# A change to a kernel

A Trainium2 kernel in raw Bass. Each change is traced through the code before it is run; then its result is given, and at the end why.

## The inputs

From the reference program:

~~~python
kernel_name = 'mk_xattn_ffn_d1_seqx_r4_db7af0'
~~~

The reference program's inputs, by name, type and shape:

~~~text
x: float32 [8, 256, 256]
ctx_1024: float32 [8, 77, 256]
itok_BxS_0_1023: int32 [8, 256]
itok_BxS2_0_2047: int32 [8, 77]
L0_xattn_q1_w: float32 [256, 256]
L0_xattn_q2_w: float32 [256, 256]
L0_xattn_kv1_w: float32 [512, 256]
L0_xattn_kv2_w: float32 [512, 256]
L0_xattn_proj_w: float32 [256, 256]
L0_xattn_proj_b: float32 [256]
L0_xattn_norm_w: float32 [256]
L0_xattn_lambda_1: float32 [1, 16, 1, 1]
L0_xattn_lambda_2: float32 [1, 16, 1, 1]
L0_ffn_gate_w: float32 [8, 256]
L0_ffn_gate_up_proj: float32 [8, 2048, 256]
L0_ffn_down_proj: float32 [8, 256, 1024]
~~~

## The kernel

This version passes the check below. Parts that the changes do not touch are left out, as marked.

~~~python
from contextlib import ExitStack
import numpy as np
import concourse.bass as bass
from concourse import mybir
F32 = mybir.dt.float32
BF16 = mybir.dt.bfloat16
F16 = mybir.dt.float16
I32 = mybir.dt.int32
U32 = mybir.dt.uint32
ALU = mybir.AluOpType
ACT = mybir.ActivationFunctionType
AX = mybir.AxisListType
P = 128
B, S, D = 8, 256, 256
SK = 77
H, HD = 16, 16
E, FF = 8, 1024
T = B * S
TT = T // P
TPB = S // P
KC = D // P
FC = FF // P
CAP = 512
SUB = CAP // P
NS = (2 * T + E * (CAP - 1)) // CAP
NTP = NS * SUB
# ... lines 27 to 31 left out
KW = BG * SK
W1N, W2N = KC * 2 * FF, FC * D
EW = 2 * (W1N + W2N)
# ... lines 35 to 38 left out
ATT = [*range(EARLY * NCH), E * NCH - 2, E * NCH - 1]
LATE = [(n, half * CH // 2) for n in range(EARLY * NCH, E * NCH - 2) for half in range(2)]
LSTG = 4
UNITS = (2, 10, 1, 1, 2, 1)
NU = sum(UNITS)
FILL = [FC * s + c for s, chunks in enumerate(((3, 4, 5, 6), (3,), (1, 3, 5, 6, 7), (1, 3, 5, 6, 7), (1, 2, 3, 5, 6, 7), (1, 2, 3, 5, 6, 7))) for c in chunks]
FILL_HI = [k - 1 if k >= 2 * FC and k % FC == 1 else k for k in FILL]
# ... lines 46 to 51 stand in the diff
        def sb(name, shape, dt):
            return ctx.enter_context(nc.sbuf_tensor(name, shape, dt))
        def sem(name):
            return ctx.enter_context(nc.semaphore(name))
        WE = sb("WE", [P, E, EW], BF16)
        FB = sb("FB", [P, 26624 // 2], BF16)
        identf = sb("identf", [P, P], F32)
        ident = identf[:, :].bitcast(BF16).rearrange("p (n two) -> p n two", two=2)[:, :, 1]
        slot_tok = sb("slot_tok", [P, NTP], I32)
        slot_w = sb("slot_w", [P, NTP], F32)
        slot_at = sb("slot_at", [1, 2 * NS], I32)
        def carver(flat, limit):
            at = [0]
            def take(n, dt=F32, parts=P):
                size = n * (2 if dt in (BF16, F16) else 4) // 2
                size += size % 2
                v = flat[0:parts, at[0]:at[0] + size]
                at[0] += size
                assert at[0] <= limit, (at[0], limit)
# ... lines 71 to 77 left out
        qst = [big(H * S, BF16).rearrange("p (h q) -> p h q", h=H) for _ in range(2)]
        kst = [big(H * 2 * SK, BF16).rearrange("p (h n) -> p h n", h=H) for _ in range(2)]
        VWP = H * VW + 16
        vp = big(B * VWP).rearrange("p (b n) -> p b n", b=B)
        wq_sb = big(KC * 2 * D).rearrange("p (k n) -> p k n", k=KC)
        bias_bc = big(D)
# ... lines 84 to 89 left out
        x2 = big(TPB * D).rearrange("p (t n) -> p t n", t=TPB)
        xmid = big(TPB * D).rearrange("p (t n) -> p t n", t=TPB)
        x2s = big(TPB * 2 * D, BF16).rearrange("p (t s n) -> p t s n", t=TPB, s=2)
        ql = big(4 * S, BF16).rearrange("p (m n) -> p m n", m=4)
        pj_sb = big(KC * D).rearrange("p (k n) -> p k n", k=KC)
        ots = big(4 * 512).rearrange("p (g n) -> p g n", g=4)
        xa = big(TPB * D).rearrange("p (t n) -> p t n", t=TPB)
        xd = big(TPB * D).rearrange("p (t n) -> p t n", t=TPB)
        mT = big(S, BF16)
        o_ab = big(TPB * 2 * D).rearrange("p (t a n) -> p t a n", t=TPB, a=2)
# ... lines 100 to 107 left out
        xn = att(TPB * D).rearrange("p (t n) -> p t n", t=TPB)
        xnT = att(KC * S).rearrange("p (k n) -> p k n", k=KC)
        qh = att(4 * S, BF16).rearrange("p (m n) -> p m n", m=4)
        wk_sb = setup(KC * 2 * D).rearrange("p (k n) -> p k n", k=KC)
        wv_sb = setup(KC * D).rearrange("p (k n) -> p k n", k=KC)
        ctx_sb = setup(KC * B * SK).rearrange("p (k n) -> p k n", k=KC)
        kh = [setup(4 * KW, BF16).rearrange("p (m n) -> p m n", m=4) for _ in range(2)]
        kl = [setup(4 * KW, BF16).rearrange("p (m n) -> p m n", m=4) for _ in range(2)]
        after = carver(tail, 2 * W1N)
        oT, x2T, sq_junk = after(KC * P), after(KC * P), after(D)
        split = [after(2 * CH, BF16).rearrange("p (s n) -> p s n", s=2) for _ in range(2)]
# ... lines 119 to 121 left out
        r_pad = after(NTP)
# ... lines 123 to 132 left out
        here = tables(2 * TT * NTP, F16).rearrange("p (g n j) -> p g n j", n=NTP, j=JL)
        rtab = rt(2 * TT * 3 * NTP, F16).rearrange("p (g k n j) -> p g k n j", k=3, n=NTP, j=JL)
# ... lines 135 to 137 left out
        r_oh = [te(rt(TT * E)) for _ in range(2)]
        r_tot, r_inc, r_slot, r_part = (et(rt(TT * E)) for _ in range(4))
# ... lines 140 to 145 left out
        r_m1, r_m2, r_top, r_diff, r_exp = (sm(TT) for _ in range(5))
# ... lines 147 to 149 left out
        r_tile, r_pos = (sm(2 * TT, F16).rearrange("p (g j) -> p g j", j=JL) for _ in range(2))
        r_sli, r_tilei, r_posi = sm(2 * TT, I32), sm(2 * TT, I32), sm(2 * TT, I32)
        r_nt, r_end, r_start, r_base, r_inv, r_size, r_gap, r_last = (rt(E) for _ in range(8))
        r_sizei = rt(E, I32)
        r_tab = rt(2 * NTP).rearrange("p (k n) -> p k n", k=2)
        r_free = rt(NTP)
        r_exf, r_lenf = rt(NS), rt(NS)
        r_past, r_here, r_left = (rt(NS * E).rearrange("p (i e) -> p i e", e=E) for _ in range(3))
        ffb = carver(FB[:, :], 13312)
        xg = [ffb(2 * D, BF16) for _ in range(2)]
        xgT = [ffb(4 * CAP, BF16).rearrange("p (c n) -> p c n", c=4) for _ in range(2)]
# ... lines 161 to 167 stand in the diff
        stage = [FB[:, 3072 + 2 * CH * n:3072 + 2 * CH * (n + 1)].bitcast(F32) for n in range(STG)]
        logits = FB[:, 7168:7168 + 2 * TT * E].bitcast(F32).rearrange("p (t e) -> p t e", t=TT)
        banks = ctx.enter_context(nc.psum_tensor("bank", [P, 8, 512], F32))
        bank = [banks[:, i, :] for i in range(8)]
        sc_bank, st_bank, v_bank, ot_bank = bank[0:2], bank[2:4], bank[4:6], bank[4]
        k_bank = [bank[0:4], [*bank[4:6], *bank[2:4]]]
        A5, A6, A7 = bank[5], bank[6], bank[7]
        up_bank, turn_bank = [bank[0:2], bank[2:4]], bank[7]
        first_bank = bank[6], bank[7], bank[5], bank[0]
        def turned_bank(n):
            return turn_bank if n < 2 * NS - 1 else bank[0]
        def y_bank(s, kc):
            return bank[4 + (KC * s + kc) % 3]
# ... lines 181 to 183 left out
        xs = nc.dram_tensor("x_parts", [T + SUB * P, 2 * D], BF16, kind="Internal").ap()
# ... lines 185 to 266 left out
        sil_ready = sem("sil_ready")
        h_ready = sem("h_ready")
        hi_ready = sem("hi_ready")
        lo_ready = sem("lo_ready")
        d_mm = sem("d_mm")
# ... lines 272 to 277 stand in the diff
        qst_in = [[sem(f"qst_in{p}{half}") for half in range(2)] for p in range(2)]
        xm_out = [sem(f"xm_out{p}") for p in range(2)]
        x2_out = [sem(f"x2_out{p}") for p in range(2)]
        stage_in = [sem(f"stage_in{p}") for p in range(STG)]
        split_out = sem("split_out")
        parked_in = sem("parked_in")
        late_in = [sem(f"late_in{p}") for p in range(LSTG)]
        late_hi = sem("late_hi")
        neg_ready = sem("neg_ready")
        diff_mm = sem("diff_mm")
        diff_ready = sem("diff_ready")
        late_lo = sem("late_lo")
        y_out = [sem(f"y_out{p}") for p in range(2)]
        xg_in = [sem(f"xg_in{p}") for p in range(2)]
        xg_first = [sem(f"xg_first{p}") for p in range(2)]
        block = ctx.enter_context(nc.Block())
        PE_PLAN = (
            ("DT", 0, -1), ("S", 2, 0), ("SC", 2, 1), ("S", 3, 0), ("X2", 0, -2), ("SC", 3, 1), ("S", 4, 0), ("S", 5, 0), ("PV", 0, 0),
            ("OT", 0, -1), ("S", 6, 0), ("S", 7, 0), ("SC", 4, 1), ("SC", 5, 1), ("DT", 1, -1), ("PJ", 0, -1), ("SC", 6, 1), ("S", 8, 0),
            ("S", 9, 0), ("SC", 7, 1), ("PV", 1, 0), ("XT", 0, 3), ("LG", 0, -2), ("SC", 8, 1), ("SC", 9, 1), ("X2", 1, -2), ("S", 10, 0),
            ("S", 11, 0), ("SC", 10, 1), ("Q", 0, 3), ("SC", 11, 1), ("OT", 1, -1), ("S", 12, 0), ("PV", 2, 0), ("S", 13, 0), ("PJ", 1, -1),
# ... lines 299 to 329 left out
        def steps(plan, end=None):
            rest = []
            for b in range(B + 3):
                for kind, i, ahead in plan:
                    if FIRST.get(kind, 0) <= b + ahead < B:
                        if end is None or b < B:
# ... lines 336 to 338 left out
            assert end is None or sorted(rest) == sorted(end)
            for kind, n in end or ():
                yield kind, n % TPB, n // TPB
        def keys_written(engine):
            engine.wait_ge(kd_out[0], 16 * 4)
            engine.wait_ge(kd_again, 16 * 2)
            engine.wait_ge(kd_out[1], 16 * 6)
# ... lines 346 to 357 left out
        def parts(n):
            _, o, apart = piece(ATT[n])
# ... lines 360 to 363 left out
        def late_parts(j):
            n, at = LATE[j]
            _, o, apart = piece(n)
            return [WE[:, n // NCH, x + at:x + at + CH // 2] for x in (o, o + apart)]
        def x2T_of(n):
            return oT if n == TT - 1 else x2T
# ... lines 370 to 376 stand in the diff
                if b > 1:
                    sp.wait_ge(xn_ready, 2 * b if b > 2 else 2)
                sp.dma_start(xd if b == 1 else xa, x[b * S:(b + 1) * S, :].rearrange("(t p) n -> p t n", p=P)).then_inc(x1_in if b == 1 else xa_in, 16)
            load_x(0)
            for k in range(KC):
# ... lines 382 to 398 left out
            def load_late(j):
                n, at = LATE[j]
                if j < LSTG:
                    sp.wait_ge(pv_mm, H * B)
                elif j < LSTG + NU:
# ... lines 404 to 406 left out
                if j == NU:
                    sp.wait_ge(xgt_mm, SUB)
                sp.dma_start(late_stage[j % LSTG], piece(n)[0][:, at:at + CH // 2]).then_inc(late_in[j % LSTG], 16)
            def stack_out(dst, r, parts, a, done):
                rows = dst[a, r * HD:(r + 1) * HD].rearrange("d (j half) n -> j d (half n)", half=2)
                src = parts[:, 2 * a:2 * a + 2, :].rearrange("p m n -> p (m n)")
                sp.dma_start(rows, src).then_inc(done, 16)
            def queries_out(b, a):
                if b >= 2:
                    for half in range(2):
                        sp.wait_ge(qst_in[b % 2][half], 32 * (b // 2))
# ... lines 418 to 423 left out
            def keys_in(b, half):
                heads = slice(half * H // 2, (half + 1) * H // 2)
                if b >= 2:
                    sp.wait_ge(st_mm, H * (b - 2) + (half + 1) * H // 2)
                for a in range(2):
                    n = b % BG * SK
                    sp.dma_start(kst[b % 2][64 * a:64 * a + 3 * HD, heads, a * SK:(a + 1) * SK],
                                 kd[b // BG][a, :, heads, n:n + SK]).then_inc(kst_in[b % 2][half], 16)
            def queries_in(b, half):
                heads = slice(half * H // 2, (half + 1) * H // 2)
                sp.wait_ge(qd_out, 96 * (b + 1))
                for a in range(2):
                    sp.dma_start(qst[b % 2][64 * a:64 * a + QROWS, heads, :], qd[b % 2][a, :, heads, :]).then_inc(qst_in[b % 2][half], 16)
# ... lines 437 to 459 left out
            for half in range(2):
                queries_in(0, half)
# ... lines 462 to 472 left out
            for half in range(2):
                keys_in(1, half)
            for n in range(STG, SPLIT_FIRST + STG):
                load_piece(n)
            for half in range(2):
                queries_in(1, half)
            load_x(3)
            sp.wait_ge(zero_ready, 1)
            for i in range(SUB):
# ... lines 482 to 484 left out
            for kind, i, b in steps(SP_PLAN):
# ... lines 486 to 509 left out
                if kind == "W" and piece_of(b, i) is not None and piece_of(b, i) >= SPLIT_FIRST + STG:
                    load_piece(piece_of(b, i))
            for n in range(EARLY * NCH, len(ATT)):
                park_piece(n)
            def turn_tile(s, i):
                c = SUB * s + i
                sp.wait_ge(xg_in[c % 2], 16 * (c // 2))
# ... lines 517 to 522 stand in the diff
                sp.dma_start(WE[:, E - 1, 2 * W1N:EW], wd).then_inc(parked_in, 16)
            due = [FILL[j - NU - LSTG] if j >= NU + LSTG else 0 for j in range(len(LATE))]
            for j in range(LSTG, NU):
                load_late(j)
            for s in range(NS - 1):
                for half in range(2):
                    if s == E - 2 and half == 1:
# ... lines 530 to 535 stand in the diff
        @block.gpsimd
        def _(pool):
            pool_count = [0]
            def step(ins, n=pool_count):
                ins.then_inc(pool_step, 1)
# ... lines 541 to 546 left out
            def lo_part(n, quarter):
# ... lines 548 to 550 left out
                nc.gpsimd.tensor_tensor(lo[:, c], stage[n % STG][:, c], hi[:, c], ALU.subtract).then_inc(w_lo, 1)
            def routing_constants():
# ... lines 553 to 558 left out
                nc.gpsimd.iota(r_pad.rearrange("p (s i) -> p s i", i=SUB), [[0, NS], [P, SUB]], base=T + 1, channel_multiplier=1, allow_small_or_imprecise_dtypes=True).then_inc(rconst_ready, 1)
# ... lines 560 to 566 left out
            def add_epsilon(w, t, src, src_sem, k, mul, eps, done):
                pool.wait_ge(src_sem, k + 1)
                nc.gpsimd.tensor_scalar(veps[:, w, t:t + 1], src, mul, eps, ALU.mult, ALU.add).then_inc(done, 1)
# ... lines 570 to 596 left out
            for kind, i, b in steps(POOL_PLAN):
# ... lines 598 to 600 left out
                if kind == "RM":
                    add_epsilon(2, i, sumsq[:, i:i + 1], ss_ready, TPB * b + i, 1.0 / D, 1e-6, rms_var)
# ... lines 603 to 606 left out
                if kind == "L" and piece_of(b, i // 4) is not None:
# ... lines 608 to 612 left out
            def gather(c):
                if c in (4, 5):
                    pool.wait_ge(xgt_mm, c - 3)
                if c >= 6:
                    pool.wait_ge(xg_turned[c % 2], 16 * (c // 2 - 2))
                pool.indirect_dma_start(out=gathered(c), out_offset=None, in_=xs,
                                        in_offset=bass.IndirectOffsetOnAxis(ap=slot_tok[:, c:c + 1].bitcast(U32), axis=0),
                                        ).then_inc((xg_first if 2 <= c < 4 else xg_in)[c % 2], 16)
            def scatter(c):
                pool.wait_ge(y_ready, c + 1)
                if c >= SUB and c % SUB == 0:
                    for p in range(2):
                        pool.wait_ge(y_out[p], 8 * c)
                pool.indirect_dma_start(out=out, out_offset=bass.IndirectOffsetOnAxis(ap=slot_tok[:, c:c + 1].bitcast(U32), axis=0),
                                        in_=result_tile(c), in_offset=None, compute_op=ALU.add).then_inc(y_out[c % 2], 16)
            for c in range(SUB + 2):
                gather(c)
            for s in range(NS):
                if s + 1 < NS:
                    gather(SUB * (s + 1) + 2)
                    gather(SUB * (s + 1) + 3)
                if s > 0:
                    scatter(SUB * (s - 1))
                    scatter(SUB * (s - 1) + 1)
                if s + 2 < NS:
                    gather(SUB * (s + 2))
                    gather(SUB * (s + 2) + 1)
                if s > 0:
                    scatter(SUB * (s - 1) + 2)
                    scatter(SUB * (s - 1) + 3)
            for i in range(SUB):
                scatter(SUB * (NS - 1) + i)
            for p in range(2):
                pool.wait_ge(y_out[p], 8 * NTP)
        @block.scalar
        def _(act):
            def hi_part(n):
                act.wait_ge(stage_in[n % STG], 16 * (n // STG + 1))
                if n == EARLY * NCH:
                    act.wait_ge(v_ready, B)
                    keys_written(act)
                nc.scalar.activation(parts(n)[0], stage[n % STG], ACT.Copy).then_inc(w_hi, 1)
            def xnT_copy(b):
# ... lines 656 to 658 left out
                nc.scalar.activation(xnT.rearrange("p k n -> p (k n)"), A6[:, :], ACT.Copy).then_inc(xnT_ready, 1)
            def q_hi(b, a):
# ... lines 661 to 663 left out
                nc.scalar.activation(qh[:, 2 * a:2 * a + 2, :].rearrange("p m n -> p (m n)"), (A6, A7)[a][:, :], ACT.Copy).then_inc(qh_ready, 1)
            def mt_copy(b):
# ... lines 666 to 668 left out
                nc.scalar.activation(mT[0:64, :], A6[0:64, 0:S // 2].bitcast(BF16), ACT.Copy).then_inc(mT_ready, 1)
# ... lines 670 to 675 left out
            def ots_copy(b, g):
# ... lines 677 to 679 left out
                nc.scalar.activation(ots[:, g, :], ot_bank[:, :], ACT.Copy).then_inc(ots_ready, 1)
# ... lines 681 to 685 left out
            def oT_copy(n):
# ... lines 687 to 689 left out
                nc.scalar.activation(oT, bank[bank_no("OT", n)][:, 0:KC * P], ACT.Copy).then_inc(oT_ready, 1)
            def x2_hi(b, i):
# ... lines 692 to 694 left out
                nc.scalar.activation(x2s[:, i, 0, :], x2[:, i, :], ACT.Copy).then_inc(x2h_ready, 1)
            def x2T_copy(n):
# ... lines 697 to 699 left out
                elif n > 0:
                    act.wait_ge(lg_mm, n)
                nc.scalar.activation(x2T_of(n), bank[bank_no("X2", n)][:, 0:KC * P], ACT.Copy).then_inc(x2T_ready, 1)
            def keys_hi(n, m):
                act.wait_ge(kv_mm, 4 * n + m + 1)
                nc.scalar.activation(kh[n][:, m, :], k_bank[n][m][:, 0:KW], ACT.Copy, scale=SCALE).then_inc(kh_ready, 1)
            def values(b):
# ... lines 707 to 710 left out
                nc.scalar.activation(v, v_bank[b % 2][0:SK, 0:D].rearrange("p (h d) -> p h d", h=H), ACT.Copy).then_inc(v_ready, 1)
# ... lines 712 to 718 left out
            for a in range(2):
                rows = slice(64 * a, 64 * a + 2 * HD), slice(64 * a + 2 * HD, 64 * a + 3 * HD)
                for to, r in zip(rows, (2 * HD, HD)):
                    act.dma_start(kst[0][to, :, a * SK:(a + 1) * SK], kd[0][a, 0:r, :, 0:SK]).then_inc(kst_in[0][0], 16)
# ... lines 723 to 745 left out
            def late_hi_part(j):
                act.wait_ge(late_in[j % LSTG], 16 * (j // LSTG + 1))
                nc.scalar.activation(late_parts(j)[0], late_stage[j % LSTG], ACT.Copy).then_inc(late_hi, 1)
            def difference(j):
                act.wait_ge(diff_mm, j + 1)
                nc.scalar.activation(late_parts(j)[1], bank[(3, 4)[j % 2]][:, :], ACT.Copy).then_inc(diff_ready, 1)
            keys_written(act)
            for kind, i, b in steps(ACT_PLAN, ACT_END):
# ... lines 754 to 772 left out
                if kind == "H" and piece_of(b, i) is not None:
                    hi_part(piece_of(b, i))
            def xgT_copy(i):
                act.wait_ge(xgt_mm, i + 1)
                nc.scalar.activation(xgT[0][:, :, i * P:(i + 1) * P], first_bank[i][:, 0:2 * P].bitcast(BF16).rearrange("p (c n) -> p c n", c=4),
                                     ACT.Copy).then_inc(xgT_by_act, 1)
# ... lines 779 to 790 left out
            nc.scalar.activation(sq_junk[:, 0:1], sq_junk[:, 1:2], ACT.Silu)
            def silu(k):
                act.wait_ge(g_mm, k + 1)
                if k >= 2:
                    act.wait_ge(lo_ready, k - 1)
# ... lines 796 to 809 stand in the diff
                    k = FC * s + c
                    if k > 0:
# ... lines 812 to 818 stand in the diff
            yT_copy(NS - 1, 0)
        @block.vector
        def _(dve):
            count = [0]
            def step(ins):
                count[0] += 1
                ins.then_inc(dve_step, 1)
# ... lines 826 to 835 left out
            def ln1_norm(b):
                for t in range(TPB):
# ... lines 838 to 840 left out
                    nc.vector.tensor_scalar(xn[:, t, :], x_of(b)[:, t, :], mv[:, 0, t, 0:1], rstd[:, 0, t:t + 1],
                                            ALU.subtract, ALU.mult).then_inc(xn_ready, 1)
# ... lines 843 to 848 left out
            def keys_lo(n, m):
                dve.wait_ge(kh_ready, 4 * n + m + 1)
                nc.vector.scalar_tensor_tensor(out=kl[n][:, m, :], in0=k_bank[n][m][:, 0:KW], scalar=SCALE, in1=kh[n][:, m, :],
                                               op0=ALU.mult, op1=ALU.subtract).then_inc(kl_ready, 1)
# ... lines 853 to 862 left out
            def q_lo(b, a):
                dve.wait_ge(qh_ready, 2 * b + a + 1)
                m = slice(2 * a, 2 * a + 2)
                nc.vector.tensor_tensor(ql[:, m, :].rearrange("p m n -> p (m n)"), (A6, A7)[a][:, :], qh[:, m, :].rearrange("p m n -> p (m n)"),
                                        ALU.subtract).then_inc(ql_ready, 1)
# ... lines 868 to 873 left out
            def negate(b):
# ... lines 875 to 879 left out
                step(nc.vector.tensor_scalar(hi, src, -1.0, None, ALU.mult))
                nc.vector.scalar_tensor_tensor(out=lo, in0=src, scalar=-1.0, in1=hi,
                                               op0=ALU.mult, op1=ALU.subtract).then_inc(mneg_ready, 1)
# ... lines 883 to 899 left out
            for k in range(KC):
                nc.vector.tensor_scalar(pj_sb[:, k, :], pj_sb[:, k, :], normw[:, k:k + 1], None, ALU.mult).then_inc(pj_ready, 1)
# ... lines 902 to 905 left out
            for kind, i, b in steps(DVE_PLAN, DVE_END):
# ... lines 907 to 917 left out
                if kind == "DV":
                    if n == 0:
                        dve.wait_ge(pads_out, 32 * SUB)
# ... lines 921 to 929 left out
                    nc.vector.tensor_tensor(o_sb[:, i, :], o_ab[:, i, 0, :], o_ab[:, i, 1, :], ALU.add).then_inc(o_ready, 1)
                if kind == "P1":
# ... lines 932 to 936 left out
                    nc.vector.scalar_tensor_tensor(out=xmid[:, i, :], in0=bank[bank_no("PJ", n)][:, 0:D], scalar=rstd[:, 2, i:i + 1], in1=xd[:, i, :],
                                                   op0=ALU.mult, op1=ALU.add).then_inc(xm1_ready, 1)
                if kind == "P2":
                    dve.wait_ge(xm1_ready, n + 1)
                    nc.vector.tensor_tensor(xmid[:, i, :], xmid[:, i, :], bias_bc, ALU.add).then_inc(xm_ready, 1)
# ... lines 942 to 944 left out
                if kind == "N2":
# ... lines 946 to 949 left out
                    nc.vector.tensor_scalar(x2[:, i, :], xmid[:, i, :], mv[:, 1, i, 0:1], rstd[:, 1, i:i + 1],
                                            ALU.subtract, ALU.mult).then_inc(x2_ready, 1)
                if kind == "XL":
                    dve.wait_ge(x2h_ready, n + 1)
                    nc.vector.tensor_tensor(x2s[:, i, 1, :], x2[:, i, :], x2s[:, i, 0, :], ALU.subtract).then_inc(x2l_ready, 1)
                if kind == "LC":
                    if n == TT - 5:
                        keys_written(dve)
                        dve.wait_ge(v_ready, B)
                        nc.vector.tensor_scalar(nident, identf[:, :], -1.0, None, ALU.mult).then_inc(neg_ready, 1)
# ... lines 960 to 971 left out
            for c, m in ((0, r_m1), (1, r_m2)):
                step(nc.vector.tensor_reduce(m, prev, AX.X, ALU.max))
                if c == 1:
                    nc.vector.tensor_tensor(r_diff, r_m2, r_m1, ALU.subtract).then_inc(route_d, 1)
# ... lines 976 to 982 left out
            nc.vector.tensor_tensor(r_mask.rearrange("p e t -> p t e"), r_oh[0], r_oh[1], ALU.add).then_inc(route_m, 1)
# ... lines 984 to 1000 left out
            step(nc.vector.tensor_scalar(r_fits, r_fits, float(NS - E), None, ALU.is_le))
            step(nc.vector.tensor_tensor(r_extra, r_extra, bc(r_fits, E), ALU.mult))
            step(nc.vector.tensor_reduce(r_nt, r_extra.rearrange("p j e -> p e j"), AX.X, ALU.max))
            step(nc.vector.tensor_scalar(r_nt, r_nt, 1.0, None, ALU.add))
            step(nc.vector.tensor_tensor_scan(r_end, r_one8, r_nt, 0.0, ALU.mult, ALU.add))
            step(nc.vector.reciprocal(r_inv, r_nt))
            step(nc.vector.tensor_tensor(r_inv, r_inc[:, :, TT - 1], r_inv, ALU.mult))
            step(nc.vector.tensor_scalar(r_sizei, r_inv, 1.0, float(CAP), ALU.add, ALU.min))
            step(nc.vector.tensor_copy(r_size, r_sizei))
            step(nc.vector.reciprocal(r_inv, r_size))
            step(nc.vector.tensor_tensor(r_start, r_end, r_nt, ALU.subtract))
            step(nc.vector.tensor_scalar(r_base, r_start, float(CAP), None, ALU.mult))
            step(nc.vector.tensor_scalar(r_gap, r_size, -1.0, float(CAP), ALU.mult, ALU.add))
            step(nc.vector.scalar_tensor_tensor(out=r_part, in0=r_slot, scalar=0.25, in1=bc(r_inv, TT), op0=ALU.add, op1=ALU.mult))
            step(nc.vector.tensor_scalar(r_parti, r_part, -0.5, None, ALU.add))
            step(nc.vector.tensor_tensor(r_part, r_parti, bc(r_gap, TT), ALU.mult))
            step(nc.vector.tensor_tensor(r_slot, r_slot, bc(r_base, TT), ALU.add))
            step(nc.vector.tensor_tensor(r_slot, r_slot, r_part, ALU.add))
            for c in range(2):
                step(nc.vector.tensor_tensor(r_key, r_oh[c], r_slot.rearrange("p e t -> p t e"), ALU.mult))
                step(nc.vector.tensor_reduce(r_sl[:, c * TT:(c + 1) * TT], r_key, AX.X, ALU.add))
# ... lines 1022 to 1028 left out
            for q in range(RG):
# ... lines 1030 to 1033 left out
                step(nc.vector.tensor_tensor(here[:, g], r_cols[:, 0:NTP, :].unsqueeze(1).broadcast_to([P, G, NTP, JL]), spread(r_tile, NTP), ALU.is_equal))
                nc.vector.tensor_tensor(oneh[:, g], r_cols.unsqueeze(1).broadcast_to([P, G, P, JL]), spread(r_pos, P), ALU.is_equal).then_inc(route_t, 1)
                nc.vector.tensor_tensor(rtab[:, g, 0], here[:, g], spread(r_toks, NTP), ALU.mult).then_inc(route_t, 1)
            dve.wait_ge(route_mm, 2)
            toks = bank[2][:, 0:NTP]
            step(nc.vector.scalar_tensor_tensor(out=r_free, in0=toks, scalar=0.0, in1=r_pad, op0=ALU.is_equal, op1=ALU.mult))
            nc.vector.scalar_tensor_tensor(out=slot_tok[:, :], in0=toks, scalar=-1.0, in1=r_free, op0=ALU.add, op1=ALU.add).then_inc(idx_ready, 1)
            for q in range(RG):
                g = slice(q * G, (q + 1) * G)
                for k, v in ((1, halves(r_wh)), (2, halves(r_wl))):
                    nc.vector.tensor_tensor(rtab[:, g, k], here[:, g], spread(v, NTP), ALU.mult).then_inc(route_w, 1)
            every = lambda v: v.unsqueeze(1).broadcast_to([P, NS, E])
            slot_no = bc(r_iota[:, 0:NS], E)
            step(nc.vector.tensor_tensor(r_past, slot_no, every(r_end), ALU.is_ge))
            step(nc.vector.tensor_reduce(r_exf, r_past, AX.X, ALU.add))
            step(nc.vector.tensor_scalar(slot_at[:, 0:NS], r_exf[0:1, :], float(E - 1), float(EW), ALU.min, ALU.mult))
            step(nc.vector.tensor_tensor(r_here, slot_no, every(r_start), ALU.is_ge))
            step(nc.vector.tensor_tensor(r_here, r_here, r_past, ALU.subtract))
            step(nc.vector.tensor_tensor(r_last, r_start, r_size, ALU.mult))
            step(nc.vector.tensor_tensor(r_last, r_last, r_inc[:, :, TT - 1], ALU.add))
            step(nc.vector.tensor_tensor(r_left, slot_no, every(r_size), ALU.mult))
            step(nc.vector.tensor_tensor(r_left, every(r_last), r_left, ALU.subtract))
            step(nc.vector.tensor_tensor(r_left, r_left, every(r_size), ALU.min))
            step(nc.vector.tensor_tensor(r_left, r_left, r_here, ALU.mult))
            step(nc.vector.tensor_reduce(r_lenf, r_left, AX.X, ALU.add))
            nc.vector.tensor_scalar(slot_at[:, NS:2 * NS], r_lenf[0:1, :], 1.0, float(CAP), ALU.max, ALU.min).then_inc(slots_ready, 1)
            dve.wait_ge(route_mm, 3)
            step(nc.vector.tensor_copy(r_tab.rearrange("p k n -> p (k n)"), bank[1][:, 0:2 * NTP]))
            nc.vector.tensor_tensor(slot_w[:, :], r_tab[:, 0, :], r_tab[:, 1, :], ALU.add).then_inc(w_ready, 1)
            for i in (1, 3):
                dve.wait_ge(xgt_mm, i + 1)
                nc.vector.tensor_copy(xgT[0][:, :, i * P:(i + 1) * P],
                                      first_bank[i][:, 0:2 * P].bitcast(BF16).rearrange("p (c n) -> p c n", c=4)).then_inc(xgT_by_dve, 1)
            def hidden(k):
                dve.wait_ge(sil_ready, k + 1)
# ... lines 1069 to 1088 stand in the diff
                dve.wait_ge(late_hi, j + 1)
                hi, lo = late_parts(j)
                nc.vector.tensor_tensor(lo, late_stage[j % LSTG], hi, ALU.subtract).then_inc(late_lo, 1)
            for s in range(NS):
                for c in range(FC):
                    k = FC * s + c
# ... lines 1095 to 1103 stand in the diff
                    if s == NS - 1 and c == 4:
                        result(SUB * (s - 1) + 1)
                    if k in FILL:
                        late_lo_part(NU + FILL.index(k))
            hidden_lo(FC * NS - 1)
            yT_copy(NS - 1)
            for c in range(LAST, NTP):
                result(c)
        @block.tensor
        def _(pe):
# ... lines 1114 to 1120 left out
            def transposed_x(b):
                pe.wait_ge(xn_ready, TPB * (b + 1))
                A = bank_for(6, xnT_ready, b + 1)
                for k in range(KC):
                    for t in range(TPB):
                        ins = nc.tensor.transpose(A[:, k * S + t * P:k * S + (t + 1) * P], xn[:, t, k * P:(k + 1) * P], identf[:, :])
                ins.then_inc(xt_mm, 1)
            def queries(b, a):
                pe.wait_ge(wq_in, 16 * KC)
                pe.wait_ge(xnT_ready, b + 1)
                A = bank_for(6 + a, ql_ready, 2 * b + a + 1)
                for half in range(2):
                    m = 2 * a + half
                    for k in range(KC):
                        ins = nc.tensor.matmul(A[:, half * S:(half + 1) * S], wq_sb[:, k, m * P:(m + 1) * P], xnT[:, k, :],
                                               start=(k == 0), stop=(k == KC - 1))
                ins.then_inc(q_mm, 1)
            def scores_for_max(b, g):
# ... lines 1139 to 1148 left out
                for n, h in enumerate(heads):
                    ins = nc.tensor.matmul(sc_bank[g % 2][:, 2 * SK * n:2 * SK * (n + 1)], qst[b % 2][:, h, t * P:(t + 1) * P], kst[b % 2][:, h, :],
                                           start=True, stop=True)
                ins.then_inc(sc_mm, 1)
            def transposed_max(b):
                pe.wait_ge(mneg_ready, b + 1)
                A = bank_for(6, mT_ready, b + 1)
                for t in range(TPB):
                    ins = nc.tensor.transpose(A[0:64, t * 64:(t + 1) * 64].bitcast(BF16), mneg[:, t].rearrange("p a s h -> p (a s h)"), ident[:, :])
                ins.then_inc(mt_mm, 1)
            def scores(b, h):
# ... lines 1160 to 1165 left out
                for a in range(2):
                    ins = nc.tensor.matmul(st_bank[h % 2][0:SK, a * S:(a + 1) * S], kst[b % 2][:, h, a * SK:(a + 1) * SK], qst[b % 2][:, h, :],
                                           start=True, stop=True)
                ins.then_inc(st_mm, 1)
# ... lines 1170 to 1181 left out
            def heads_to_tokens(n, i):
                pe.wait_ge(ots_ready, 4 * (n // TPB) + 4)
                for a in range(2):
                    A = bank_for((2 if n == TT - 1 else 5) + a, o_ready, n + 1)
                    for g in range(4):
                        c = a * S + i * P
                        ins = nc.tensor.transpose(A[:, g * P:(g + 1) * P], ots[:, g, c:c + P], identf[:, :])
                ins.then_inc(dt_mm, 1)
            def turned(src, src_sem, n, done, bank_no, taken_by):
                pe.wait_ge(src_sem, n + 1)
                A = bank_for(bank_no, taken_by, n + 1)
                for k in range(KC):
                    ins = nc.tensor.transpose(A[:, k * P:(k + 1) * P], src[:, k * P:(k + 1) * P], identf[:, :])
                ins.then_inc(done, 1)
            def product(src, src_sem, n, weights, width, done, bank_no, taken_by):
                pe.wait_ge(src_sem, n + 1)
                A = bank_for(bank_no, taken_by, n + 1)
                for k in range(KC):
                    ins = nc.tensor.matmul(A[:, 0:width], src[:, k * P:(k + 1) * P], weights[:, k, :], start=(k == 0), stop=(k == KC - 1))
                ins.then_inc(done, 1)
# ... lines 1202 to 1205 left out
            def keys(n):
                for m in range(4):
                    if n == 1 and m >= 2:
                        pe.wait_ge(kl_ready, m + 1)
                    for k in range(KC):
                        ins = nc.tensor.matmul(k_bank[n][m][:, 0:KW], wk_sb[:, k, m * P:(m + 1) * P], ctx_sb[:, k, n * KW:(n + 1) * KW],
                                               start=(k == 0), stop=(k == KC - 1))
                    ins.then_inc(kv_mm, 1)
            def values(b):
# ... lines 1215 to 1220 left out
                for k in range(KC):
                    ins = nc.tensor.matmul(v_bank[b % 2][0:SK, 0:D], ctx_sb[:, k, b * SK:(b + 1) * SK], wv_sb[:, k, :],
                                           start=(k == 0), stop=(k == KC - 1))
                ins.then_inc(v_mm, 1)
# ... lines 1225 to 1262 left out
            def differences(n):
                for j in range(unit[0], unit[0] + n):
# ... lines 1265 to 1272 left out
                    to = bank[(3, 4)[j % 2]][:, :]
                    nc.tensor.matmul(to, identf[:, :], late_stage[j % LSTG], start=True, stop=False)
                    nc.tensor.matmul(to, nident, late_parts(j)[0], start=False, stop=True).then_inc(diff_mm, 1)
# ... lines 1276 to 1308 left out
            for j in range(2 * TT):
# ... lines 1310 to 1314 left out
                ins = nc.tensor.matmul(bank[2][:, 0:NTP], oneh[:, g, :, o], rtab[:, g, 0, :, o], start=(j == 0), stop=(j == 2 * TT - 1))
            ins.then_inc(route_mm, 1)
            differences(UNITS[3])
            for j in range(2 * TT):
# ... lines 1319 to 1321 left out
                ins = nc.tensor.matmul(bank[1][:, 0:2 * NTP], oneh[:, g, :, o], rtab[:, g, 1:3, :, o].rearrange("p k n -> p (k n)"),
                                       start=(j == 0), stop=(j == 2 * TT - 1))
            ins.then_inc(route_mm, 1)
            wf = WE[:, :, :].rearrange("p e n -> p (e n)")
            long = [nc.tensor.shape_register(n) for n in range(2)]
            def turned_rows(i):
                pe.wait_ge((xg_in if i < 2 else xg_first)[i % 2], 16)
                A = first_bank[i][:, 0:2 * P].bitcast(BF16)
                for c in range(4):
                    ins = nc.tensor.transpose(A[:, c * P:(c + 1) * P], gathered(i)[:, c * P:(c + 1) * P], ident[:, :])
                ins.then_inc(xgt_mm, 1)
            clamped = "the vector engine bounds the table by min and max before it stores it"
            def slot_table():
                _, v = nc.values_load_multi_w_load_instructions(slot_at[0:1, :], engines=[pe.engine], min_val=0, max_val=(E - 1) * EW,
                                                                skip_runtime_bounds_check_because=clamped)
                return v[0:NS], [nc.s_assert_within(n, 1, CAP, skip_runtime_bounds_check_because=clamped) for n in v[NS:2 * NS]]
            def set_length(s):
                pe.move_shape([long[s % 2]], [[(1, length[s])]])
            def up(s, c, at):
                k = FC * s + c
# ... lines 1342 to 1356 left out
                terms = [(kc, wpart, part) for kc in range(KC) for wpart, part in ((0, 0), (0, 1), (1, 0))]
                for gu in range(2):
                    to = up_bank[k % 2][gu][:, :].shape_from_register(long[s % 2])
                    for z, (kc, wpart, part) in enumerate(terms):
                        o = wpart * W1N + kc * 2 * FF + gu * FF + c * P
                        ins = nc.tensor.matmul(to, wf[:, bass.ds(at + o, P)], xgT[s % 2][:, 2 * part + kc, :].shape_from_register(long[s % 2]),
                                               start=(z == 0), stop=(z == len(terms) - 1))
                ins.then_inc(g_mm, 1)
            def down(s, c, at):
                k = FC * s + c
                pe.wait_ge(lo_ready, k + 1)
                for kc in range(KC):
                    before = KC * s + kc - 3
                    if c == 0 and before >= 0:
                        pe.wait_ge(yT_ready[before % KC], before // KC + 1)
                    to = y_bank(s, kc)[:, :].shape_from_register(long[s % 2])
                    for wpart, part in ((0, 0), (0, 1), (1, 0)):
# ... lines 1374 to 1380 stand in the diff
                for kc in range(KC):
                    pe.wait_ge(yT_ready[kc], s + 1)
                if 0 < 2 * s + half < 2 * NS - 1:
                    pe.wait_ge(y_ready, 2 * (2 * s + half))
                for i in range(2):
                    r = (2 * half + i) * P
                    for kc in range(KC):
                        ins = nc.tensor.transpose(turned_bank(2 * s + half)[:, i * D + kc * P:i * D + (kc + 1) * P], yT[:, kc, r:r + P], identf[:, :])
                ins.then_inc(yt_mm, 1)
# ... lines 1390 to 1395 left out
            at, length = slot_table()
# ... lines 1397 to 1399 left out
            pe.wait_ge(w_lo, 4 * EARLY * NCH)
            for s in range(NS):
                for c in range(FC):
                    up(s, c, at[s])
                    if c >= 2:
# ... lines 1405 to 1413 stand in the diff
            down(NS - 1, FC - 2, at[NS - 1])
            down(NS - 1, FC - 1, at[NS - 1])
            turned_result(NS - 1, 0)
            turned_result(NS - 1, 1)
_SHAPES = {"x": (T, D), "ctxT": (D, B * SK), "wqT": (D, 2 * D), "wkT": (D, 2 * D), "wvT": (D, D), "projT": (D, D),
           "proj_b": (D,), "norm_w": (D, 1), "lam1": (H,), "lam2": (H,), "gateT": (D, E), "w1": (E, P, W1N), "w2": (E, P, W2N)}
def kernel(**inputs):
# ... lines 1421 to 1425 left out
    def by_half(w1, w2):
        return np.stack([w1, w2]).reshape(2, H // 2, 2, HD, D).transpose(4, 0, 2, 1, 3).reshape(D, 2 * D)
    arrays = {
        "x": a["x"].reshape(T, D),
        "ctxT": a["ctx_1024"].reshape(B * SK, D).T,
        "wqT": by_half(a["L0_xattn_q1_w"], a["L0_xattn_q2_w"]),
        "wkT": by_half(kv1[:D], kv2[:D]),
        "wvT": kv1[D:].T,
        "projT": a["L0_xattn_proj_w"].T,
        "proj_b": a["L0_xattn_proj_b"],
        "norm_w": a["L0_xattn_norm_w"].reshape(D, 1),
# ... lines 1437 to 1440 left out
        "w2": a["L0_ffn_down_proj"].transpose(0, 2, 1).reshape(E, FC, P, D).transpose(0, 2, 1, 3).reshape(E, P, W2N),
# ... lines 1442 to 1444 left out
    out = nc.dram_tensor("out", (T + SUB * P, D), F32, kind="ExternalOutput").ap()
    moe_attention_kernel(nc, *args, out)
    r = _run(nc, [{k: cont(v) for k, v in arrays.items()}], core_ids=[0])
    return r.results[0]["out"][:T].reshape(B, S, D)
~~~

## The check

Each version is built for the chip and then run in the instruction-level simulator with its race detector on. The run must end, and the outputs must be finite and agree with the reference within bounds. A version can fail by a data race, a semaphore race, a deadlock, NaN or inf, wrong values, a read of memory that it has not written, or a refusal by the build. The simulator fills memory that was never written with NaN and refuses most reads of bytes that still belong to an earlier tile.

## Change 1, to the kernel above

~~~diff
--- before.py
+++ after.py
@@ -46,6 +46,7 @@
 JL = 4
 LAST = NTP - SUB
 RG = 4
+BY_DMA = range(6, NS - 2)
 def moe_attention_kernel(nc, x, ctxT, wqT, wkT, wvT, projT, proj_b, norm_w, lam1, lam2, gateT, w1, w2, out):
     ctx = ExitStack()
     with ctx:
@@ -161,7 +162,8 @@
         hid = [ffb(CAP) for _ in range(2)]
         hT = [ffb(2 * CAP, BF16).rearrange("p (s n) -> p s n", s=2) for _ in range(3)]
         yT = ffb(KC * CAP).rearrange("p (k n) -> p k n", k=KC)
-        y_sb = [ffb(D) for _ in range(2)]
+        y_parts = yT.rearrange("p k n -> p (k n)").bitcast(BF16).rearrange("p (i k f) -> p i k f", i=SUB, k=2 * KC)
+        y_sb = [ffb(D) for _ in range(2)] + [hT[2].rearrange("p s n -> p (s n)")[:, 2 * D * i:2 * D * (i + 1)].bitcast(F32) for i in range(2)]
         spare = carver(FB[:, 7680:13312], 5632)
         pr = [tail[:, 2 * W1N + 1024 * n:2 * W1N + 1024 * (n + 1)].bitcast(F32) for n in range(4)] + [spare(512) for _ in range(4)]
         late_stage = [tail[:, 2 * W1N + CH * n:2 * W1N + CH * (n + 1)].bitcast(F32) for n in range(LSTG)]
@@ -272,6 +274,9 @@
         yT_ready = [sem(f"yT{kc}_ready") for kc in range(KC)]
         yt_mm = sem("yt_mm")
         y_ready = sem("y_ready")
+        yh_ready = sem("yh_ready")
+        y_turned = [sem(f"y_turned{i}") for i in range(SUB)]
+        yw_ready = sem("yw_ready")
         dve_step = sem("dve_step")
         pool_step = sem("pool_step")
         kst_in = [[sem(f"kst_in{p}{half}") for half in range(2)] for p in range(2)]
@@ -370,7 +375,19 @@
         def gathered(c):
             return y_sb[c % 2].bitcast(BF16) if 2 <= c < 4 else xg[c % 2]
         def result_tile(c):
-            return xg[c % 2].bitcast(F32) if LAST <= c < LAST + 2 else y_sb[c % 2]
+            return xg[c % 2].bitcast(F32) if LAST <= c < LAST + 2 else y_sb[c % (SUB if c >= SUB * BY_DMA[0] else 2)]
+        def h_buffer(k):
+            return k % 3 if k < FC * BY_DMA[0] else k % 2
+        def h_before(k):
+            return next((j for j in range(k - 1, -1, -1) if h_buffer(j) == h_buffer(k)), None)
+        def turned_by_pe(s):
+            return 2 * (s - sum(n < s for n in BY_DMA))
+        def y_parts_free(engine, s):
+            if s - 1 in BY_DMA:
+                for i in range(SUB):
+                    engine.wait_ge(y_turned[i], 16 * (BY_DMA.index(s - 1) + 1))
+            elif s > 0:
+                engine.wait_ge(yt_mm, turned_by_pe(s))
         @block.sync
         def _(sp):
             def load_x(b):
@@ -517,6 +534,12 @@
                 if s >= 2:
                     sp.wait_ge(g_mm, FC * (s - 1))
                 sp.dma_start(xgT[s % 2][:, :, i * P:(i + 1) * P], xg[c % 2].rearrange("p (k f) -> p k f", k=4), transpose=True).then_inc(xg_turned[c % 2], 16)
+            def turn_result(s, i):
+                c = SUB * s + i
+                for kc in range(KC):
+                    sp.wait_ge(yT_ready[kc], s + 1)
+                sp.wait_ge(y_out[c % 2], 16 * (c // 2 - (s > BY_DMA[0])))
+                sp.dma_start(y_sb[i].bitcast(BF16).rearrange("p (k f) -> p k f", k=2 * KC), y_parts[:, i], transpose=True).then_inc(y_turned[i], 16)
             def park_in():
                 sp.wait_ge(split_out, 64)
                 sp.wait_ge(late_lo, len(LATE) - NU)
@@ -530,6 +553,9 @@
                         park_in()
                     for i in range(2):
                         turn_tile(s + 1, 2 * half + i)
+                    if s - 1 in BY_DMA:
+                        for i in range(2):
+                            turn_result(s - 1, 2 * half + i)
                     for j in range(NU, len(LATE)):
                         if FC * s + (0, 3)[half] <= due[j] < FC * s + (3, FC)[half]:
                             load_late(j)
@@ -796,14 +822,22 @@
                 nc.scalar.activation(hid[k % 2], up_bank[k % 2][0][:, :], ACT.Silu).then_inc(sil_ready, 1)
             def hidden_hi(k):
                 act.wait_ge(h_ready, k + 1)
-                if k >= 3:
-                    act.wait_ge(d_mm, k - 2)
-                nc.scalar.activation(hT[k % 3][:, 0, :], hid[k % 2], ACT.Copy).then_inc(hi_ready, 1)
+                if h_before(k) is not None:
+                    act.wait_ge(d_mm, h_before(k) + 1)
+                nc.scalar.activation(hT[h_buffer(k)][:, 0, :], hid[k % 2], ACT.Copy).then_inc(hi_ready, 1)
             def yT_copy(s, kc):
                 act.wait_ge(d_mm, FC * (s + 1))
-                if s > 0:
-                    act.wait_ge(yt_mm, 2 * s)
+                y_parts_free(act, s)
                 nc.scalar.activation(yT[:, kc, :], y_bank(s, kc)[:, :], ACT.Copy).then_inc(yT_ready[kc], 1)
+            def result_hi(s, kc):
+                act.wait_ge(d_mm, FC * (s + 1))
+                y_parts_free(act, s)
+                nc.scalar.activation(y_parts[:, :, kc, :], y_bank(s, kc).rearrange("p (i f) -> p i f", i=SUB), ACT.Copy).then_inc(yh_ready, 1)
+            def weighted_hi(c):
+                act.wait_ge(y_turned[c % SUB], 16 * (BY_DMA.index(c // SUB) + 1))
+                act.wait_ge(y_ready, c)
+                nc.scalar.activation(turn_bank[:, c % 2 * D:(c % 2 + 1) * D], y_sb[c % SUB].bitcast(BF16)[:, 0:D], ACT.Copy,
+                                     scale=slot_w[:, c:c + 1]).then_inc(yw_ready, 1)
             act.wait_ge(idx_ready, 1)
             for s in range(NS):
                 for c in range(FC):
@@ -812,7 +846,14 @@
                         hidden_hi(k - 1)
                     silu(k)
                     if c in (1, 2) and s > 0:
-                        yT_copy(s - 1, c - 1)
+                        if s - 1 in BY_DMA:
+                            result_hi(s - 1, c - 1)
+                        else:
+                            yT_copy(s - 1, c - 1)
+                    if c in (5, 6, 7) and s - 1 in BY_DMA:
+                        weighted_hi(SUB * (s - 1) + c - 5)
+                    if c == 0 and s - 2 in BY_DMA:
+                        weighted_hi(SUB * (s - 1) - 1)
                     if k in FILL_HI:
                         late_hi_part(NU + FILL_HI.index(k))
             hidden_hi(FC * NS - 1)
@@ -1069,20 +1110,28 @@
                 nc.vector.tensor_tensor(hid[k % 2], hid[k % 2], up_bank[k % 2][1][:, :], ALU.mult).then_inc(h_ready, 1)
             def hidden_lo(k):
                 dve.wait_ge(hi_ready, k + 1)
-                nc.vector.tensor_tensor(hT[k % 3][:, 1, :], hid[k % 2], hT[k % 3][:, 0, :], ALU.subtract).then_inc(lo_ready, 1)
+                nc.vector.tensor_tensor(hT[h_buffer(k)][:, 1, :], hid[k % 2], hT[h_buffer(k)][:, 0, :], ALU.subtract).then_inc(lo_ready, 1)
             def yT_copy(s):
                 dve.wait_ge(d_mm, FC * (s + 1))
                 if s > 0:
                     dve.wait_ge(yt_mm, 2 * s)
                 nc.vector.tensor_copy(yT[:, 1, :], y_bank(s, 1)[:, :]).then_inc(yT_ready[1], 1)
+            def result_lo(s, kc):
+                dve.wait_ge(yh_ready, KC * BY_DMA.index(s) + kc + 1)
+                nc.vector.tensor_tensor(y_parts[:, :, KC + kc, :], y_bank(s, kc).rearrange("p (i f) -> p i f", i=SUB), y_parts[:, :, kc, :], ALU.subtract).then_inc(yT_ready[kc], 1)
             def result(c):
-                dve.wait_ge(yt_mm, c // 2 + 1)
+                if c // SUB in BY_DMA:
+                    dve.wait_ge(yw_ready, c - SUB * BY_DMA[0] + 1)
+                    nc.vector.scalar_tensor_tensor(out=y_sb[c % SUB], in0=y_sb[c % SUB].bitcast(BF16)[:, D:2 * D], scalar=slot_w[:, c:c + 1],
+                                                   in1=turn_bank[:, c % 2 * D:(c % 2 + 1) * D], op0=ALU.mult, op1=ALU.add).then_inc(y_ready, 1)
+                    return
+                dve.wait_ge(yt_mm, turned_by_pe(c // SUB) + c % SUB // 2 + 1)
                 if LAST <= c < LAST + 2:
                     dve.wait_ge(xg_turned[c % 2], 32 * (NS - 1))
                 elif c >= LAST + 2:
                     dve.wait_ge(y_out[c % 2], 16 * (c // 2 - 1))
                 elif c >= 2:
-                    dve.wait_ge(y_out[c % 2], 16 * (c // 2))
+                    dve.wait_ge(y_out[c % 2], 16 * (c // 2 - (c // SUB > BY_DMA[0])))
                 turned = turned_bank(c // 2)[:, c % 2 * D:(c % 2 + 1) * D]
                 nc.vector.tensor_scalar(result_tile(c), turned, slot_w[:, c:c + 1], None, ALU.mult).then_inc(y_ready, 1)
             def late_lo_part(j):
@@ -1095,9 +1144,17 @@
                     if k > 0:
                         hidden_lo(k - 1)
                     hidden(k)
-                    if c in (4, 5, 7) and 0 < s < NS - 1:
+                    if s - 1 in BY_DMA:
+                        if c in (2, 3):
+                            result_lo(s - 1, c - 2)
+                        if c in (6, 7):
+                            result(SUB * (s - 1) + c - 6)
+                    elif c in (4, 5, 7) and 0 < s < NS - 1:
                         result(SUB * (s - 1) + (4, 5, 7).index(c))
-                    if c == 0 and s > 1:
+                    if s - 2 in BY_DMA:
+                        if c < 2:
+                            result(SUB * (s - 2) + 2 + c)
+                    elif c == 0 and s > 1:
                         result(SUB * (s - 1) - 1)
                     if s == NS - 1 and c in (4, 6, 7):
                         result(SUB * (s - 1) + (4, 0, 6, 7).index(c))
@@ -1374,7 +1431,7 @@
                         o = 2 * W1N + wpart * W2N + c * D + kc * P
                         first = c == 0 and wpart == 0 and part == 0
                         last = c == FC - 1 and wpart == 1
-                        ins = nc.tensor.matmul(to, wf[:, bass.ds(at + o, P)], hT[k % 3][:, part, :].shape_from_register(long[s % 2]),
+                        ins = nc.tensor.matmul(to, wf[:, bass.ds(at + o, P)], hT[h_buffer(k)][:, part, :].shape_from_register(long[s % 2]),
                                                start=first, stop=last, skip_group_check=True)
                 ins.then_inc(d_mm, 1)
             def turned_result(s, half):
@@ -1405,9 +1462,9 @@
                         down(s, c - 2, at[s])
                     elif s > 0:
                         down(s - 1, FC - 2 + c, at[s - 1])
-                    if c == 3 and s > 0:
+                    if c == 3 and s > 0 and s - 1 not in BY_DMA:
                         turned_result(s - 1, 0)
-                    if c == (6 if s < NS - 1 else 5) and s > 0:
+                    if c == (6 if s < NS - 1 else 5) and s > 0 and s - 1 not in BY_DMA:
                         turned_result(s - 1, 1)
                     if c == 3 and s + 1 < NS:
                         set_length(s + 1)
~~~

### Trace

1. The hunks in order.
- `BY_DMA = range(6, NS - 2)`. NS = (4096 + 8·511)//512 = 15, so it holds slots 6..12.
- `y_parts` is a bf16 view of `yT`. `y_sb` gains two tiles carved from `hT[2]`.
- New semaphores: `yh_ready`, `y_turned[0..3]`, `yw_ready`.
- `result_tile`, `h_buffer`, `h_before`, `turned_by_pe` and `y_parts_free` are new or altered.
- SP: `turn_result`, and its place in the slot loop.
- ACT: `hidden_hi` waits by `h_before`; `yT_copy` uses `y_parts_free`; `result_hi` and `weighted_hi` are new, with their places in the loop.
- DVE: `hidden_lo` index, `result_lo`, `result`, and the loop. `yT_copy(s)` is context only.
- PE: `down` reads `hT[h_buffer(k)]`; `turned_result` is skipped for slots 6..12.

2. Sizes. `yT` is 2·512 fp32, which is 2048 bf16, viewed as 4·4·128 = 2048. `hT[2]` is 1024 bf16; its halves of 512 bf16 are 256 fp32 each, equal to D. No space is added.

3. Is `hT[2]` free when it becomes `y_sb[2]` and `y_sb[3]`? `h_buffer(47)` = 2 is its last use; from k = 48 the buffers are 0 and 1. `turn_result(6, 2)` waits `yT_ready[kc]` at 7. That count comes from `result_lo(6, kc)`, behind `result_hi`, which waits `d_mm` at 56. `down` number 48 is therefore complete. Closed.

4. Does the two-buffer rotation stall? `h_before(48)` = 45, `h_before(49)` = 46, `h_before(50)` = 48. `hidden_hi(50)` waits `d_mm` 49, which is down k = 48. PE issues that after `up` of k = 50, and it needs `lo_ready` 49. DVE runs `hidden_lo(48)` in iteration 49. No cycle is formed.

5. Layout of the transpose. The source `y_parts[:, i]` holds, per partition d, four blocks of 128 tokens: hi of kc 0, hi of kc 1, lo of kc 0, lo of kc 1. The destination row of a token is then 256 hi values and 256 lo values in bf16. `weighted_hi` reads `[:, 0:D]` and `result` reads `[:, D:2 * D]`, which match. The source is 2-byte, the destination is SBUF, and the issue is from SP, as the Trainium skill requires of a plain DMA transpose (SP or ACT). All these transposes are on SP.

6. Does `result` destroy its own input? Output element j covers bytes 4j..4j+3; lo element m sits at byte 512 + 2m. Output j overwrites m = 2j−256 and 2j−255, never above j for j ≤ 255. The other input is in PSUM, so no two-port mode applies. ACT read the hi half before `yw_ready`. Closed.

7. Bank 7. `weighted_hi(c)` waits `y_ready` at c, so `result(c-1)` has finished reading. `result(c)` waits `yw_ready` at c−23. For c = 24, `y_ready` 24 also means the PE-turned tiles of slot 5 are consumed. At slot 13, `turned_result(13, 0)` waits `y_ready` at 52, meaning `result(51)` is done. ACT, DVE and PE are serialised there.

8. First DMA slot, s = 6, consumed while slot 7 runs. `turn_result(6, 0)` waits `y_out[0]` at 192, which is scatter 22. `turn_result(6, 2)` waits 16·13 = 208, which is scatter 24. Can scatter 24 run while SP sits there? It needs `result(24)`, in DVE slot 7 at c = 6, and the preceding `gather(34)`, which needs `xg_turned[0]` 240. That is met by `turn_tile(8, 0)`, issued in the earlier half. It progresses.

9. A middle slot, s = 8: `turn_result(8, 0)`, c = 32, waits `y_out[0]` at 16·15 = 240, meant to be scatter 28. Can scatter 30 be in flight at that point? `turn_result(7, 2)` waits only 224 (scatter 26), and `scatter(30)` waits only `y_ready` 31. `result` for a DMA slot has no `y_out` wait. In printed lines, then, scatters 28 and 30 may overlap on `y_out[0]`, and 240 might be met by a mixture. The Trainium skill's DMA page warns of just this when two DMAs in flight share a semaphore. This is a possible semaphore race; `scatter(32)` itself waits the full 256. By usual timing scatter 28 lands long before, so whether it is flagged depends on how the detector orders the two scatters.

10. Count `yt_mm` now. `turned_result` increments it once per half. PE calls it in the loop for slot s−1 only if `s - 1 not in BY_DMA`: slots 0..5 and 13, giving 12 + 2 = 14. Then slot 14 after the loop adds 2, giving 16 in all. `turned_by_pe(14)` = 2·(14−7) = 14 agrees.

11. Who still waits on the old count? `act.yT_copy(14, 0)` uses `y_parts_free(act, 14)`: slot 13 is not in `BY_DMA`, so it waits 14, which is correct. `result(56)` waits 14 + 0 + 1 = 15, correct. But DVE's `yT_copy(s)` is unaltered:
`dve.wait_ge(yt_mm, 2 * s)`.
It is called once, as `yT_copy(NS - 1)`, so it waits 28.

12. Could `yt_mm` reach 28? Before the change the count at that point was 2·14 = 28 exactly, and the earlier `result` wait `c // 2 + 1` fits two increments per slot with no other source. After the change only 14 have come by then, and the remaining two are from `turned_result(14, 0)` and `turned_result(14, 1)`. Those wait `yT_ready[kc]` at 15 for both kc. `yT_ready[1]` has 14 before slot 14; its fifteenth increment is attached to the `tensor_copy` behind the DVE wait. DVE waits for 28 and PE waits for DVE. Even without PE's wait the total would be 16.

13. What hangs with it: `result(56..59)` come after on DVE, so the Pool's `scatter(56)` waits `y_ready` 57 for ever. Nothing else printed raises `yt_mm`.

14. Remaining check, y banks. `down(s, 0)` waits `yT_ready` for the third-previous bank user; for DMA slots `result_lo` gives it after reading the bank, and `result_hi` read before that through `yh_ready`. `KC * BY_DMA.index(s) + kc + 1` matches one increment per `result_hi`. Closed.

15. Weighing. The DVE wait for 28 against at most 16 is certain on every schedule and stops the last slot. The overlap on `y_out` in step 9 comes earlier in the run but is only possible. The forecast is that the run never ends, stuck at the DVE's `yT_copy(14)`.

Verdict before the run: it deadlocks (chance of passing: 3 in 100).

### Result

The version failed with a semaphore race.

~~~text
SemaphoreRace: DVE (I-5404) waits for semaphore $225 y_out0 >= 400, which can be met by Pool (I-1738) (incremented it to 400) and also by Pool (I-1746) (incremented it to 416): on hardware the wait may pass after either.
~~~

## Trying a fix

Step 9 found this overlap at `turn_result`. Here DVE's `result(52)` waits for 16·(26−1) = 400 on `y_out0`, Pool's `scatter(48)`; `scatter(50)`, raising it to 416, may already be in flight. Ordering the scatters themselves mends both waits. Steps 11 and 12 give a second fault, DVE's `yT_copy`.

~~~diff
--- before.py
+++ after.py
@@ -650,4 +650,6 @@
                     for p in range(2):
                         pool.wait_ge(y_out[p], 8 * c)
+                elif c % SUB >= 2:
+                    pool.wait_ge(y_out[c % 2], 16 * (c // 2))
                 pool.indirect_dma_start(out=out, out_offset=bass.IndirectOffsetOnAxis(ap=slot_tok[:, c:c + 1].bitcast(U32), axis=0),
                                         in_=result_tile(c), in_offset=None, compute_op=ALU.add).then_inc(y_out[c % 2], 16)
@@ -1114,6 +1116,5 @@
             def yT_copy(s):
                 dve.wait_ge(d_mm, FC * (s + 1))
-                if s > 0:
-                    dve.wait_ge(yt_mm, 2 * s)
+                y_parts_free(dve, s)
                 nc.vector.tensor_copy(yT[:, 1, :], y_bank(s, 1)[:, :]).then_inc(yT_ready[1], 1)
             def result_lo(s, kc):
~~~

Each scatter now follows the landing of the scatter two before it, so 416 comes after 400, and the SP waits gain the same order. The Pool waits only for scatters it has already issued, so no cycle arises. `yT_copy(14)` now waits for 14, which slots 0 to 5 and 13 supply. No semaphore or space is added. The remaining risk is a data race or wrong values that the first fault hid. Chance of passing: 85 in 100.

The patched version passed the check.

The pass confirms that the scatter order removes the reported race and that the whole run now ends; it was not run on a chip. No run tested `y_parts_free(dve, s)` alone. The patch cures the fault but orders more than needed: it gives up the overlap of scatters two apart, even in slot 14, where `scatter(58)` now waits for `scatter(56)`. The transposes by DMA stay.

## Why change 1 failed

For a wait for at least a count, an uncounted increment is safe when it is ordered after the wait or after the counted increments. The check's message applies this rule, and the overlapping scatters had neither order.

Before the change, `result(c)` for these tiles waited `16 * (c // 2)`, which counts the scatter two tiles back, and the next scatter needed that result through `y_ready`. The scatters on one semaphore were thus ordered through DVE. After the change `result(50)` returns before any `y_out` wait, and `turn_result(12, 2)` ahead of it waits only for 384, `scatter(46)`.

A chip could be harmed: the Trainium skill's DMA page says two DMAs in flight on one semaphore can fill the count early, so `y_sb[0]` could be overwritten while `scatter(48)` still reads it (not run).

The trace in hindsight. Step 9 found the mechanism at the SP wait, on scatters 28 and 30, then set it aside with "By usual timing scatter 28 lands long before". No line orders the two, and the check asks what order is guaranteed. Before that SP wait, `turn_tile(10, 0)` waits for `gather(40)`, which the Pool issues after `scatter(28)`; no gather follows `scatter(48)`. That may be why the message names the DVE wait and not that SP wait, but no run shows it.

No step evaluated `result`'s own `y_out` wait for slot 13, where `16 * (c // 2 - (c // SUB > BY_DMA[0]))` leaves the next scatter, `scatter(50)`, uncounted although it can be issued before the wait.

Step 15 ranked the hang first. `result(52)` runs in slot 14 at c = 4, ahead of DVE's `yT_copy(NS - 1)` after the loop, so the race is met earlier. The hang itself recounts correctly, 28 awaited against at most 16, but no run showed it. The patched version removes it with `y_parts_free(dve, s)`.

To carry over. When a change lowers the count awaited on a DMA completion semaphore, check whether a transfer that is no longer counted may be issued both before the wait and before the counted transfers have landed. If so, usual timing does not close the question; a semaphore per tile, or a wait that orders the transfers themselves, does.
